# A change to a kernel

A Trainium2 kernel in raw Bass. Each change is traced through the code before it is run; then its result is given, and at the end why.

## The inputs

From the reference program:

~~~python
kernel_name = 'mk_seq_preln_d2_jaxref_r8_4b84d8'
~~~

The reference program's inputs, by name, type and shape:

~~~text
L0_attn_in_features: float32 [16, 256, 128]
L0_attn_Wq: float32 [128, 128]
L0_attn_Wk: float32 [128, 128]
L0_attn_Wv: float32 [128, 128]
L0_attn_Wo: float32 [128, 128]
L0_ffn_router_w: float32 [128, 8]
L0_ffn_router_b: float32 [8]
L0_ffn_w1: float32 [8, 128, 512]
L0_ffn_b1: float32 [8, 512]
L0_ffn_w2: float32 [8, 512, 128]
L0_ffn_b2: float32 [8, 128]
L1_attn_wq: float32 [64, 128]
L1_attn_wk: float32 [64, 128]
L1_attn_wv: float32 [64, 128]
L1_attn_wo: float32 [128, 64]
L1_ffn_w_gate: float32 [128, 8]
L1_ffn_b_gate: float32 [8]
L1_ffn_W1: float32 [8, 128, 512]
L1_ffn_b1: float32 [8, 512]
L1_ffn_W2: float32 [8, 512, 128]
L1_ffn_b2: float32 [8, 128]
~~~

## The kernel

This version passes the check below. Parts that the changes do not touch are left out, as marked.

~~~python
import concourse.bass as bass
from concourse import mybir
from concourse.alu_op_type import AluOpType as ALU
from contextlib import ExitStack
F32 = mybir.dt.float32
BF16 = mybir.dt.bfloat16
I32 = mybir.dt.int32
ACT = mybir.ActivationFunctionType
AX = mybir.AxisListType
P = 128
NSEQ, S, D = 16, 256, 128
TPS = S // P
NT = NSEQ * TPS
H, DH = 16, 8
NQ = H // 4
EPS = 1e-5
NPART = 3
E = 8
# ... lines 19 to 34 left out
def scatter_rows(nc, t, scattered, k, i):
    nc.gpsimd.indirect_dma_start(out=t["queue0"], out_offset=bass.IndirectOffsetOnAxis(ap=t["rseats"][:, k, i:i + 1], axis=0),
                                 in_=t["rxr"][:, i, k, :], in_offset=None).then_inc(scattered, 16)
def causal_attention(nc, t, dram, scratch):
# ... lines 39 to 43 left out
    x, mean, rstd = t["x"], t["mean"], t["rstd"]
    with ExitStack() as ctx:
        def sb(name, shape, dt):
            return ctx.enter_context(nc.sbuf_tensor(name, shape, dt))
        def sem(name):
            return ctx.enter_context(nc.semaphore(name))
        xn = sb("xn", [P, TPS, D], F32)
        xnT = [sb(f"xnT{i}", [D, S], F32) for i in range(NB)]
        parts = [sb(f"parts{i}", [P, 2, NPART, S], BF16) for i in range(2)]
        idle = sb("idle", [P, 1], F32)
        resid = sb("resid", [P, 2, S], F32)
        ones_row = sb("ones_row", [NPART, P], BF16)
        mx = sb("mx", [P, TPS, H], F32)
        mres = sb("mres", [P, TPS, H], F32)
        mpad = sb("mpad", [P, TPS, P], BF16)
        mparts = mpad[:, :, 0:NPART * H].rearrange("p s (a h) -> p s a h", h=H)
        mT = sb("mT", [NPART * H, S], BF16)
        pT = [sb(f"pT{u}", [P, 3 * 512], F32) for u in range(NQ)]
        oT = [sb(f"oT{i}", [P, NQ // 2, S], F32) for i in range(2)]
        rcp = sb("rcp", [P, TPS, H], F32)
        on = sb("on", [P, TPS, D], F32)
        turn = sb("turn", [P, NQ], F32)
        onT = sb("onT", [D, S], F32)
        rxr, rseats, top, filled, cst = t["rxr"], t["rseats"], t["top"], t["filled"], t["cst"]
        rxrT = [sb(f"rxrT{i}", [D, 512], F32) for i in range(2)]
        rlg, rcand, rl2, rcmax = sb("rlg", [P, 8, E], F32), sb("rcand", [P, 8, E], F32), sb("rl2", [P, 8, E], F32), sb("rcmax", [P, 8], F32)
        rpick, rplace, rposf = sb("rpick", [P, 17, E], BF16), sb("rplace", [P, 16, E], F32), sb("rposf", [P, 16], F32)
# ... lines 71 to 76 left out
        xn_ready, xnT_done, xnT_ready = sem("xn_ready"), sem("xnT_done"), sem("xnT_ready")
        qk_done, part1_ready, resid_ready = sem("qk_done"), sem("part1_ready"), sem("resid_ready")
        part2_ready, parts_ready = sem("part2_ready"), sem("parts_ready")
        parts_stored = [sem(f"parts_stored{i}") for i in range(2)]
        stack_loaded = [sem(f"stack_loaded{i}") for i in range(NB)]
        def transfers(c, r, n, k):
            return (c + (n - r)) * (k * 16 // n)
        unit_done, unit_reduced = sem("unit_done"), sem("unit_reduced")
        msplit, mparts_ready = sem("msplit"), sem("mparts_ready")
        mT_done, mT_ready, mrows_loaded = sem("mT_done"), sem("mT_ready"), sem("mrows_loaded")
        v_done, v_ready = sem("v_done"), sem("v_ready")
        scores_done, probs_ready, probs_causal, av_done, oT_ready = sem("scores_done"), sem("probs_ready"), sem("probs_causal"), sem("av_done"), sem("oT_ready")
        o_done, rcp_ready, on_ready = sem("o_done"), sem("rcp_ready"), sem("on_ready")
        onT_done, onT_ready, out_done, x_added = sem("onT_done"), sem("onT_ready"), sem("out_done"), sem("x_added")
        stats_done = sem("stats_done")
        x_early, x_rest, wqk_loaded, wvo_loaded, consts_loaded = sem("x_early"), sem("x_rest"), sem("wqk_loaded"), sem("wvo_loaded"), sem("consts_loaded")
        blank, ident_ready, ones_ready, vaug_ready, eps_ready = sem("blank"), sem("ident_ready"), sem("ones_ready"), sem("vaug_ready"), sem("eps_ready")
        ones_loaded = sem("ones_loaded")
        scaling, var_ready, std_ready = sem("scaling"), sem("var_ready"), sem("std_ready")
        stats, ntmp = t["stats"], t["ntmp"]
        r_step, r_var_ready, r_std_ready, r_xr_ready = sem("r_step"), sem("r_var_ready"), sem("r_std_ready"), sem("r_xr_ready")
        r_xrT_done, r_xrT_ready, r_both_ready = sem("r_xrT_done"), sem("r_xrT_ready"), sem("r_both_ready")
        r_lg_done, r_lg_read, r_picked, r_ranked = sem("r_lg_done"), sem("r_lg_read"), sem("r_picked"), sem("r_ranked")
        r_rank_read, r_seated, scattered = sem("r_rank_read"), sem("r_seated"), t["scattered"]
# ... lines 101 to 119 left out
        def load_keys(eng, c, r):
            for i in range(NPART):
                rows = slice(NPART * i * DH, NPART * (i + 1) * DH)
                eng.dma_start(kst[r][rows, :, :], scratch[r % 2][1].rearrange("a d h s -> (a d) (h s)")).then_inc(stack_loaded[r], 16)
        def load_queries(eng, c, r):
            for i in range(NPART):
                for a in range(NPART):
                    rows = slice((NPART * i + a) * DH, (NPART * i + a + 1) * DH)
                    eng.dma_start(qst[r][rows, :, :], scratch[r % 2][0, i].rearrange("d h s -> d (h s)")).then_inc(stack_loaded[r], 16)
        def run(eng, body, prologue, tail):
            prologue()
            for b in range(NSEQ):
                body(b, b % NB, s1=b + LEAD < NSEQ, s2=b + 1 < NSEQ, s4=b > 0)
            tail(NSEQ - 1, (NSEQ - 1) % NB)
        @block.tensor
        def _(pe):
            def transpose_x(c, r, normed):
                pe.wait_ge(xn_ready, c + 1)
# ... lines 138 to 144 left out
                for s in range(TPS):
                    last = nc.tensor.transpose(mix_ps[:, bank_of(c), s * P:(s + 1) * P], xn[:, s, :], ident[:])
                last.then_inc(xnT_done, 1)
            def turn_rows(b, g, h, pair):
# ... lines 149 to 155 left out
                if bank == 1:
                    pe.wait_ge(resid_ready, min(b + LEAD, NSEQ))
                for k in range(2):
                    last = nc.tensor.transpose(mix_ps[:, bank, S + k * P:S + (k + 1) * P], rxr[:, i + k, 0, 0:D], ident[:])
# ... lines 160 to 175 left out
                nc.tensor.matmul(out.rearrange("p j e -> p (j e)"), t["before"][:], rpick[:, 0:J + 1, :].rearrange("p j e -> p (j e)"),
                                 start=True, stop=False, skip_group_check=True)
# ... lines 178 to 226 left out
            def scores(c, r, u):
# ... lines 228 to 234 left out
                for bk in range(3):
                    keys = slice(0, P) if bk < 2 else slice(P, S)
# ... lines 237 to 261 left out
            def transpose_o(c, r):
                pe.wait_ge(oT_ready, c + 1)
                if counts(c):
                    pe.wait_ge(x_added, c)
# ... lines 266 to 269 left out
                last.then_inc(o_done, 1)
            def t_v(c):
                return c + 2 if not isinstance(c, int) else min(c + 2, NSEQ)
# ... lines 273 to 297 left out
            def body(b, r, s1=True, s2=True, s4=True):
                before, after, later = (r - 1) % NB, (r + 1) % NB, (r + LEAD) % NB
                projected = b + LEAD + 1 if s1 else NSEQ
# ... lines 301 to 357 left out
        def _(act):
            def copy_xT(c, r):
# ... lines 360 to 364 left out
                nc.scalar.copy(xnT[r][:], mix_ps[:, bank_of(c), 0:S]).then_inc(xnT_ready, 1)
            def first_part(c, r):
# ... lines 367 to 369 left out
                nc.scalar.copy(parts[r % 2][:, :, 0, :], mix_ps[:, bank_of(c), :].rearrange("p (w s) -> p w s", w=2)).then_inc(part1_ready, 1)
            def copy_mT(c, r):
# ... lines 372 to 374 left out
                nc.scalar.copy(mT[:], max_ps[:, 0, :].bitcast(BF16)[0:NPART * H, 0:S]).then_inc(mT_ready, 1)
            def exp(c, u):
# ... lines 377 to 379 left out
                nc.scalar.activation(pT[u][:], sc_ps[:].rearrange("p a s -> p (a s)"), ACT.Exp,
                                     scale=float(DH) ** -0.5).then_inc(probs_ready, 1)
            def take_oT(c, r):
                act.wait_ge(av_done, NQ * (c + 1))
                nc.scalar.copy(oT[r % 2][:].rearrange("p u s -> p (u s)"), av_ps[:]).then_inc(oT_ready, 1)
            def copy_onT(c):
# ... lines 386 to 388 left out
                nc.scalar.copy(onT[:], mix_ps[:, 0, 0:S]).then_inc(onT_ready, 1)
            def route_deviations(g):
                first, n = ROUTED[g]
                act.wait_ge(r_var_ready, g + 1)
                nc.scalar.activation(ntmp[:, 4, first:first + n], ntmp[:, 3, first:first + n], ACT.Sqrt, bias=t["eps"][:]).then_inc(r_std_ready, 1)
                nc.scalar.activation(idle[:], t["eps"][:], ACT.Exp)
            def take_rows(g, h, pair):
# ... lines 396 to 402 left out
                nc.scalar.copy(rxrT[h][:, 2 * pair * P:(2 * pair + 2) * P], mix_ps[:, 1 - pair, S:2 * S]).then_inc(r_xrT_ready, 1)
            def second_rows(g, h):
                first, n = half(g, h)
                act.wait_ge(r_xr_ready, first + n)
                nc.scalar.copy(rxr[:, first:first + n, 1, 0:D], rxr[:, first:first + n, 0, 0:D]).then_inc(r_both_ready, 1)
            def take_v(c, r):
# ... lines 409 to 412 left out
                for i in range(2):
                    nc.scalar.copy(pairs[:, :, i, (DH + 1) * i:(DH + 1) * i + DH],
                                   mix_ps[:, v_bank(c), 0:S].rearrange("p (g i d) -> p g i d", i=2, d=DH)[:, :, i, :]).then_inc(v_ready, 1)
            def standard_deviations(n, tiles):
                act.wait_ge(var_ready, n)
                nc.scalar.activation(ntmp[:, 4, tiles], ntmp[:, 3, tiles], ACT.Sqrt, bias=t["eps"][:]).then_inc(std_ready, 1)
            def prologue():
# ... lines 420 to 425 left out
                standard_deviations(1, slice(0, EARLY))
# ... lines 427 to 436 left out
                standard_deviations(2, slice(EARLY, NT))
# ... lines 438 to 474 left out
        def _(dve):
# ... lines 476 to 480 left out
            def scales(n, first, end):
                ts = slice(first, end)
                me, m2e, mo, m2o = stats[:, ts, 1], stats[:, ts, 2], stats[:, ts, 4], stats[:, ts, 5]
                dve.wait_ge(scaling, 4 * n - 3)
                nc.vector.tensor_tensor(mean[:, ts], me, mo, ALU.add)
                nc.vector.tensor_tensor(ntmp[:, 0, ts], me, mo, ALU.subtract)
                nc.vector.tensor_tensor(ntmp[:, 1, ts], m2e, m2o, ALU.add).then_inc(scaling, 1)
                dve.wait_ge(scaling, 4 * n - 2)
                nc.vector.tensor_scalar(mean[:, ts], mean[:, ts], 0.5, None, ALU.mult)
# ... lines 490 to 495 left out
                nc.vector.reciprocal(rstd[:, ts], ntmp[:, 4, ts]).then_inc(scaling, 1)
                dve.wait_ge(scaling, 4 * n)
            def normalise(c):
                if counts(c):
                    dve.wait_ge(xnT_done, c)
                for s in range(TPS):
                    i = c * TPS + s
                    last = nc.vector.tensor_scalar(xn[:, s, :], x[:, bass.ds(i, 1), :].rearrange("p a d -> p (a d)"),
                                                   mean[:, bass.ds(i, 1)], rstd[:, bass.ds(i, 1)], ALU.subtract, ALU.mult)
                last.then_inc(xn_ready, 1)
            def residual(c, r):
# ... lines 507 to 509 left out
                nc.vector.tensor_tensor(resid[:], mix_ps[:, bank_of(c), :].rearrange("p (w s) -> p w s", w=2), parts[r % 2][:, :, 0, :],
                                        ALU.subtract).then_inc(resid_ready, 1)
# ... lines 512 to 523 left out
            def split_max(c):
# ... lines 525 to 529 left out
                nc.vector.scalar_tensor_tensor(out=mres[:], in0=mx[:], scalar=-1.0, in1=mparts[:, :, 0, :],
                                               op0=ALU.mult, op1=ALU.subtract).then_inc(msplit, 1)
# ... lines 532 to 534 left out
                nc.vector.tensor_tensor(mparts[:, :, 2, :], mres[:], mparts[:, :, 1, :], ALU.subtract).then_inc(mparts_ready, 1)
            def normalise_o(c):
                dve.wait_ge(o_done, c + 1)
# ... lines 538 to 548 left out
            def add_x(c):
                dve.wait_ge(out_done, c + 1)
                xs = x[:, bass.ds(c * TPS, TPS), :].rearrange("p s d -> p (s d)")
                nc.vector.tensor_tensor(xs, mix_ps[:, 0, S:2 * S], xs, ALU.add).then_inc(x_added, 1)
                dve.wait_ge(x_added, c + 1)
# ... lines 554 to 561 left out
            def route_scales(g):
                first, n = ROUTED[g]
                ts = slice(first, first + n)
                me, m2e, mo, m2o = stats[:, ts, 1], stats[:, ts, 2], stats[:, ts, 4], stats[:, ts, 5]
                dve.wait_ge(stats_done, (first + n) // TPS)
                dve.wait_ge(xn_ready, (first + n) // TPS)
                nc.vector.tensor_tensor(mean[:, ts], me, mo, ALU.add)
                nc.vector.tensor_tensor(ntmp[:, 0, ts], me, mo, ALU.subtract)
                link(nc.vector.tensor_tensor(ntmp[:, 1, ts], m2e, m2o, ALU.add))
                nc.vector.tensor_scalar(mean[:, ts], mean[:, ts], 0.5, None, ALU.mult)
# ... lines 572 to 575 left out
            def route_inverse(g):
                first, n = ROUTED[g]
                dve.wait_ge(r_std_ready, g + 1)
                link(nc.vector.reciprocal(rstd[:, first:first + n], ntmp[:, 4, first:first + n]))
            def route_rows(g, lo, hi):
                first, n = ROUTED[g]
                for i in range(first + lo, first + min(hi, n)):
                    nc.vector.tensor_scalar(rxr[:, i, 0, 0:D], x[:, i, :], mean[:, i:i + 1], rstd[:, i:i + 1],
                                            ALU.subtract, ALU.mult).then_inc(r_xr_ready, 1)
# ... lines 585 to 631 left out
            def take_constants():
                dve.wait_ge(consts_loaded, 16 * 10)
                nc.vector.tensor_copy(t["before"][:], t["tri"][:, 0:P])
                nc.vector.tensor_copy(t["onesb"][:], t["tri"][:, P:2 * P])
                nc.vector.tensor_copy(rxr[:, :, :, D:D + 1].bitcast(I32).rearrange("p t k a -> p t (k a)"), t["ids"][:])
# ... lines 637 to 639 left out
            def prologue():
# ... lines 641 to 657 left out
                token_stats(EARLY, (EARLY + NT) // 2, 0)
                residual(2, 2)
                token_stats((EARLY + NT) // 2, NT, 1)
                scales(2, EARLY, NT)
# ... lines 662 to 667 left out
            def body(b, r, s1=True, s2=True, s4=True):
# ... lines 669 to 716 left out
                if b == NSEQ - 1:
# ... lines 718 to 730 left out
        def _(pool):
            def other_parts(c, r):
                pool.wait_ge(part2_ready, c + 1)
                nc.gpsimd.tensor_tensor(parts[r % 2][:, :, 2, :], resid[:], parts[r % 2][:, :, 1, :],
                                        ALU.subtract).then_inc(parts_ready, 1)
            def drop_future(c, u):
                pool.wait_ge(probs_ready, c * NQ + u + 1)
                nc.gpsimd.tensor_tensor(turn[:, u:u + 1], t["eps"][:], t["eps"][:], ALU.add)
# ... lines 739 to 786 left out
        def _(sp):
# ... lines 788 to 803 left out
            def prologue():
# ... lines 805 to 808 left out
                sp.dma_start(x[:, EARLY:NT, :], xv[:, EARLY:NT, :]).then_inc(x_rest, 16)
# ... lines 810 to 824 left out
            def body(b, r, s1=True, s2=True, s4=True):
# ... lines 826 to 829 left out
                if b == NSEQ - 2:
# ... lines 831 to 837 left out
CAP = NT * P
# ... lines 839 to 843 left out
def n_tiles(slots):
    return 2 * (((slots * NT * P - E) // RT + E + 1) // 2)
# ... lines 846 to 855 left out
def count_tiles(nc, t, link, whole, out):
# ... lines 857 to 860 left out
    if whole:
        link(nc.vector.scalar_tensor_tensor(out=ends[:, 0:E], in0=filled[:], scalar=float(1 - RT), in1=region, op0=ALU.add, op1=ALU.subtract))
    else:
        link(nc.vector.tensor_tensor(ends[:, 0:E], filled[:], region, ALU.subtract))
# ... lines 865 to 870 left out
def count_whole(nc, t, link, p):
    tl, taken = t["tables"][1], t["tables"][10]
    count_tiles(nc, t, link, True, tl[:, 0:E])
    if p:
        link(nc.vector.tensor_tensor(tl[:, 0:E], tl[:, 0:E], taken[:, 0:E], ALU.subtract))
    sum_tiles(nc, t, link, E)
def count_rest(nc, t, link):
    tl, taken = t["tables"][1], t["tables"][10]
    count_tiles(nc, t, link, False, tl[:, 0:E])
    link(nc.vector.tensor_tensor(tl[:, 0:E], tl[:, 0:E], taken[:, 0:E], ALU.subtract))
# ... lines 881 to 883 left out
def count_late(nc, t, link):
    tl, taken = t["tables"][1], t["tables"][10]
    count_tiles(nc, t, link, False, tl[:, E:2 * E])
    link(nc.vector.tensor_tensor(tl[:, 0:E], taken[:, E:2 * E], taken[:, 0:E], ALU.subtract))
    link(nc.vector.tensor_tensor(tl[:, E:2 * E], tl[:, E:2 * E], taken[:, E:2 * E], ALU.subtract))
    sum_tiles(nc, t, link, 2 * E)
def find_experts(nc, t, link, span, base, v, last, again):
    _, tl, ends, past, here, ef, first, _, left, _, taken, _ = t["tables"]
# ... lines 892 to 910 left out
def find_rows(nc, dve, t, link, span, base, v, last, again, tabled):
    _, _, ends, past, here, ef, first, row, left, padf, taken, upto = t["tables"]
# ... lines 913 to 916 left out
    row, left, ef, first = row[:, 0:n], left[:, 0:n], ef[:, 0:n], first[:, 0:n]
    link(nc.vector.tensor_tensor(row, tix, first, ALU.subtract))
# ... lines 919 to 923 left out
    if last:
# ... lines 925 to 928 left out
        link(nc.vector.tensor_tensor(left, left, row, ALU.subtract))
        link(nc.vector.tensor_tensor(padf[:, 0:n], seat_no.to_broadcast([P, n]), left, ALU.is_ge))
        link(nc.vector.tensor_scalar(t["pads"][:, base + 2 * i:base + 2 * j], padf[:, 0:n], float(NOWHERE), None, ALU.mult))
    else:
        link(nc.vector.tensor_scalar(upto[:, 1:E + 1], ends[:, 0:E], float(n), None, ALU.min))
        if again:
            link(nc.vector.tensor_tensor(taken[:, 0:E], taken[:, 0:E], upto[:, 1:E + 1], ALU.add))
            link(nc.vector.tensor_tensor(taken[:, 0:E], taken[:, 0:E], upto[:, 0:E], ALU.subtract))
        else:
            link(nc.vector.tensor_tensor(taken[:, 0:E], upto[:, 1:E + 1], upto[:, 0:E], ALU.subtract))
# ... lines 939 to 941 left out
SCALED = ((0, 2), (2, 2), (4, 3), (7, 4), (11, 2), (13, 3))
LATER = ((0, 8), (8, 8), (16, 6), (22, 6), (28, 4))
PIECES = ((0, 2), (2, 2), (4, 4), (8, 4), (12, 4), (16, 6), (22, 4), (26, 6))
FIRST_PIECES = 6
def scatter_choice(nc, t, j):
    nc.gpsimd.indirect_dma_start(out=t["queue1"], out_offset=bass.IndirectOffsetOnAxis(ap=t["rseats"][:, 0, j:j + 1], axis=0),
                                 in_=t["rxr"][:, j, :, :].rearrange("p k a -> p (k a)"),
                                 in_offset=None).then_inc(t["scattered1" if j < LATE else "scattered_d"], 16)
def experts(nc, t, dram, ys):
    GT = NT - LATE
    J = 2 * GT
    CUTS = ((0, 4), (4, 4), (8, GT - 8))
    W0, W1, WL = D + 1, 2 * (D + 1), D + E
    SLOT, RING = 33, YRING
    SLOTS = NSEQ + 4
    ts = slice(LATE, NT)
    pads, tidx, ident, wpack = t["pads"], t["tidx"], t["ident"], t["wpack0"]
    queue = (t["queue0"], t["queue1"])
    x, mean, rstd, stats, ntmp, top, filled, cst = (t[n] for n in ("x", "mean", "rstd", "stats", "ntmp", "top", "filled", "cst"))
    rxr, rseats, gates, loaded = t["rxr"], t["rseats"], t["gates"], t["loaded"]
# ... lines 962 to 964 left out
    with ExitStack() as ctx:
        def sb(name, shape, dt=F32):
            return ctx.enter_context(nc.sbuf_tensor(f"{name}_e", shape, dt))
        def ring(name, shape, n=2, dt=F32):
            return [sb(f"{name}{i}", shape, dt) for i in range(n)]
        def ps(name, shape):
            return ctx.enter_context(nc.psum_tensor(f"{name}_e", shape, F32))
        def sem(name):
            return ctx.enter_context(nc.semaphore(f"{name}_e"))
        xt, xT, hT, yt = ring("xt", [P, 2, W1], XRING), ring("xT", [P, 2 * RT]), ring("hT", [P, 2, FC, RT]), ring("yt", [P, 2, D], RING)
        wb = ring("wb", [P, 2, PK + D], 4)
        go = ring("go", [P, 2], RING, I32)
        back = sb("back", [P, 2, LATE, D])
        flat = back[:].rearrange("p k t d -> p (k t d)")
        xrT = [flat[:, h * 4 * P:(h + 1) * 4 * P] for h in range(3)]
        lg1, cand1, l2 = (sb(n, [P, GT, E]) for n in ("lg1", "cand1", "l2"))
        cmax1, pick1 = sb("cmax1", [P, GT]), sb("pick1", [P, J + 1, E], BF16)
        place1, posf1, gtmp = sb("place1", [P, J, E]), sb("posf1", [P, J]), sb("gtmp", [P, 3, NT])
        AT, B, BT, centre, wrc = sb("AT", [D, D]), sb("B", [D, WL]), sb("BT", [D, D]), sb("centre", [D, D]), sb("wrc", [D, E])
        xn, xnT = ring("xn", [P, TPS, D]), ring("xnT", [D, S])
        g_sb, t1, m_sb = ring("g", [D, D]), ring("t1", [D, D]), ring("m", [D, WL + E])
        shift, turn = sb("shift", [P, NT]), sb("turn", [P, 2 * len(LATER) + 1])
        terms, lg, gexp, gsum = sb("terms", [P, NT, 2 * E]), sb("lg", [P, NT, E]), sb("gexp", [P, 8, E]), sb("gsum", [P, 8])
        cand, cmax = sb("cand", [P, 8, E]), sb("cmax", [P, 8])
        pick, place, posf = sb("pick", [P, 9, E], BF16), sb("place", [P, 8, E]), sb("posf", [P, 8])
        h_ps = [ps(f"h_ps{i}", [P, 2, 512]) for i in range(2)]
        xT_ps, l_ps = ps("xT_ps", [P, 512]), ps("l_ps", [P, 512])
        y_ps = [ps(f"y_ps{i}", [P, 512]) for i in range(2)]
        ranks1 = l_ps[:, 0:(J + 1) * E].rearrange("p (j e) -> p j e", e=E)
        x_ps, g_ps, t1_ps = h_ps[1][:, 0, 0:S], h_ps[1][:, 0, S:S + D], h_ps[1][:, 0, S + D:S + 2 * D]
        m_ps = h_ps[1][:, 1, 0:WL]
        o_ps = l_ps[:, 0:TPS * (WL + E)].rearrange("p (s d) -> p s d", s=TPS)
        xt_loaded = [sem(f"xt_loaded{i}") for i in range(XRING)]
        y_stored = t["y_stored"]
        xT_done, xT_ready, w_ready, go_ready, biased = sem("xT_done"), sem("xT_ready"), sem("w_ready"), sem("go_ready"), sem("biased")
        h_done, hT_ready, y_done, y_ready, step = sem("h_done"), sem("hT_ready"), sem("y_done"), sem("y_ready"), sem("step")
        var1_ready, std1_ready = sem("var1_ready"), sem("std1_ready")
        xr1_ready, both_ready, xrT_done, xrT_ready = sem("xr1_ready"), sem("both_ready"), sem("xrT_done"), sem("xrT_ready")
        lg1_done, picked1, ranked1, seated1, gate1_exp = sem("lg1_done"), sem("picked1"), sem("ranked1"), sem("seated1"), sem("gate1_exp")
        weighed, added, combined = sem("weighed"), sem("added"), sem("combined")
# ... lines 1005 to 1011 stand in the diff
        closes = {0: 1, 2: 2, 5: 3, 9: 4, 11: 5}
        joins = {0: (3,), 1: (4,), 2: (5, 6), 3: (7, 8), 4: (9,), 5: (10,), 8: (11,), 9: (12,), 10: (13, 14), 11: (15,)}
        routed = {(first + n) // TPS: g for g, (first, n) in enumerate(LATER)}
        halves = [(g, first + h, min(4, n - h)) for g, (first, n) in enumerate(LATER) for h in range(0, n, 4)]
        def piece_of(j):
            return [c for c, (first, n) in enumerate(PIECES) if first <= j < first + n][0]
        def place_of(j):
            return j if j < LATE else j - LATE
        def rows_at(i):
            return [h for h, (g, first, n) in enumerate(halves) if sum(LATER[g]) // TPS + 2 + (first - LATER[g][0]) // 4 == i]
        def choices(i):
            return [g for g, (first, n) in enumerate(LATER) if (first + n) // TPS + 1 == i]
        def ranks_of(g):
            bank = y_ps[0] if g < 3 else h_ps[1][:, 1, 256:512]
            return bank[:, 0:(LATER[g][1] + 1) * E].rearrange("p (j e) -> p j e", e=E)
# ... lines 1027 to 1041 left out
        def _(pool):
            last_place = [pool.to_reg(2 * NT * P - 1), pool.to_reg(NT * P - 1)]
# ... lines 1044 to 1064 left out
            def scatter(g, lo, hi):
                first, n = LATER[g]
# ... lines 1067 to 1088 left out
            for g in range(1, 4):
                scatter(g, 0, LATER[g][1])
            give(NI1)
            scatter(4, 0, LATER[4][1])
# ... lines 1093 to 1097 left out
        def _(sp):
# ... lines 1099 to 1126 left out
            def store_tail(w, e):
                if w:
                    sp.wait_ge(seated, len(LATER) + 1)
# ... lines 1130 to 1133 left out
            def load_back(c):
                first, n = PIECES[c]
                if c == FIRST_PIECES:
                    sp.wait_ge(combined, NT - LATE)
# ... lines 1138 to 1161 left out
        def _(dve):
# ... lines 1163 to 1194 left out
            def late_scales():
                me, m2e, mo, m2o = (stats[:, ts, k] for k in (1, 2, 4, 5))
                nc.vector.tensor_tensor(mean[:, ts], me, mo, ALU.add)
                nc.vector.tensor_tensor(ntmp[:, 0, ts], me, mo, ALU.subtract)
                link(nc.vector.tensor_tensor(ntmp[:, 1, ts], m2e, m2o, ALU.add))
                nc.vector.tensor_scalar(mean[:, ts], mean[:, ts], 0.5, None, ALU.mult)
# ... lines 1201 to 1204 left out
            def late_rows():
                dve.wait_ge(std1_ready, 1)
                link(nc.vector.reciprocal(rstd[:, ts], ntmp[:, 4, ts]))
                for i in range(LATE, NT):
                    nc.vector.tensor_scalar(rxr[:, i, 0, 0:D], x[:, i, :], mean[:, i:i + 1], rstd[:, i:i + 1],
                                            ALU.subtract, ALU.mult).then_inc(xr1_ready, 1)
# ... lines 1211 to 1221 left out
            def choose_second():
# ... lines 1223 to 1225 left out
                nc.vector.tensor_tensor(gtmp[:, 0, :], top[:, 1, :], top[:, 0, :], ALU.subtract).then_inc(picked1, 1)
# ... lines 1227 to 1247 left out
                return last
            def scales(first, n):
                tt = slice(first, first + n)
                me, m2e, mo, m2o = stats[:, tt, 1], stats[:, tt, 2], stats[:, tt, 4], stats[:, tt, 5]
                nc.vector.tensor_tensor(mean[:, tt], me, mo, ALU.add)
                nc.vector.tensor_tensor(ntmp[:, 0, tt], me, mo, ALU.subtract)
                link(nc.vector.tensor_tensor(ntmp[:, 1, tt], m2e, m2o, ALU.add))
                nc.vector.tensor_scalar(mean[:, tt], mean[:, tt], 0.5, None, ALU.mult)
                link(nc.vector.scalar_tensor_tensor(out=ntmp[:, 2, tt], in0=ntmp[:, 0, tt], scalar=0.25, in1=ntmp[:, 0, tt],
                                                    op0=ALU.mult, op1=ALU.mult))
                nc.vector.scalar_tensor_tensor(out=ntmp[:, 3, tt], in0=ntmp[:, 1, tt], scalar=1.0 / D, in1=ntmp[:, 2, tt],
                                               op0=ALU.mult, op1=ALU.add).then_inc(var_ready, 1)
            def inverse(n, first, k):
                dve.wait_ge(std_ready, n + 1)
                link(nc.vector.reciprocal(rstd[:, first:first + k], ntmp[:, 4, first:first + k]))
            def normalise(i):
                if i >= 2:
                    dve.wait_ge(g_done, i - 1)
                for s in range(TPS):
                    j = i * TPS + s
                    last = nc.vector.tensor_scalar(xn[i % 2][:, s, :], x[:, j, :], mean[:, j:j + 1], rstd[:, j:j + 1], ALU.subtract, ALU.mult)
# ... lines 1269 to 1282 stand in the diff
                first, n = LATER[g]
                tt = slice(first, first + n)
                src, topk = lg[:, tt, :], top[:, 0, tt]
                nc.vector.scalar_tensor_tensor(out=shift[:, tt], in0=mean[:, tt], scalar=-1.0, in1=rstd[:, tt],
                                               op0=ALU.mult, op1=ALU.mult).then_inc(shift_ready, 1)
                link(nc.vector.tensor_tensor(src, src, over_e(rstd[:, tt]), ALU.mult))
                link(nc.vector.tensor_tensor(src, src, t["br1"][:].unsqueeze(1).to_broadcast([P, n, E]), ALU.add))
                link(nc.vector.reduce_max(topk, src, axis=AX.X))
                link(nc.vector.tensor_tensor(cand[:, 0:n, :], src, over_e(topk), ALU.is_equal))
                link(nc.vector.tensor_tensor(cand[:, 0:n, :], cand[:, 0:n, :], cst[:, 0:E].unsqueeze(1).to_broadcast([P, n, E]), ALU.mult))
                link(nc.vector.reduce_max(cmax[:, 0:n], cand[:, 0:n, :], axis=AX.X))
                if g:
                    dve.wait_ge(ranked, g)
                    if n < LATER[g - 1][1]:
# ... lines 1297 to 1301 left out
                nc.vector.tensor_tensor(gexp[:, 0:n, :], src, over_e(topk), ALU.subtract).then_inc(gate_in, 1)
            def gate(g):
                first, n = LATER[g]
                dve.wait_ge(gate_exp, g + 1)
                link(nc.vector.reduce_sum(gsum[:, 0:n], gexp[:, 0:n, :], axis=AX.X))
                nc.vector.reciprocal(rxr[:, first:first + n, 1, D], gsum[:, 0:n]).then_inc(gated, 1)
            def seat(g):
                first, n = LATER[g]
                ranks = ranks_of(g)
                dve.wait_ge(ranked, g + 1)
                link(nc.vector.tensor_tensor(place[:, 0:n, :], ranks[:, 0:n, :], filled[:].unsqueeze(1).to_broadcast([P, n, E]), ALU.add))
                nc.vector.tensor_tensor(filled[:], ranks[:, n, :], filled[:], ALU.add)
                link(nc.vector.tensor_tensor(place[:, 0:n, :], place[:, 0:n, :], pick[:, 0:n, :], ALU.mult))
                link(nc.vector.reduce_sum(posf[:, 0:n], place[:, 0:n, :], axis=AX.X))
                nc.vector.tensor_copy(rseats[:, 0, first:first + n], posf[:, 0:n]).then_inc(seated, 1)
                dve.wait_ge(seated, g + 1)
            def slot(i):
                if i - 1 in closes:
                    n, k = SCALED[closes[i - 1]]
                    inverse(root_closed(i - 1), TPS * n, TPS * k)
                if i + 1 < NSEQ:
                    normalise(i + 1)
                for c in joins.get(i, ()):
                    last = combine_rows(c)
                if i in closes:
                    link(last)
                    n, k = SCALED[closes[i]]
                    scales(TPS * n, TPS * k)
                for g in choices(i - 2):
                    seat(g)
                    gate(g)
                if 0 <= i - 1 < NSEQ:
                    last = add_x(i - 1)
                    if i in routed:
                        link(last)
                        dve.wait_ge(xn_ready, i)
                        join_terms(*LATER[routed[i]])
                        scales(*LATER[routed[i]])
                if i - 1 in routed:
                    inverse(root_routed(i - 1), *LATER[routed[i - 1]])
                for g in choices(i):
                    choose(g)
            def first_work(i):
# ... lines 1345 to 1363 left out
                if i == 11:
                    find_rows(nc, dve, t, link, PHASES[2], 0, 2 * E, True, True, 3)
                if i == 12:
                    nc.vector.tensor_scalar(centre[:], ident[:], -1.0 / D, None, ALU.add).then_inc(centre_ready, 1)
                    nc.vector.memset(pick[:], 0.0)
                    link(nc.vector.tensor_copy(filled[:], region))
                if i == 13:
                    set_gates()
                if i == SLOT - 3:
                    combine_rows(0)
                if i == SLOT - 2:
                    link(combine_rows(1))
                    scales(0, TPS * SCALED[0][1])
                if i == SLOT - 1:
                    combine_rows(2)
                    inverse(0, 0, TPS * SCALED[0][1])
                    normalise(0)
                if i >= SLOT:
                    slot(i - SLOT)
            def second_work(i):
                if i < 3:
                    slot(SLOTS - 3 + i)
                if i == 2:
                    nc.vector.tensor_copy(t["tails"][:], filled[:]).then_inc(seated, 1)
                    count_rest(nc, t, link)
                    find_experts(nc, t, link, SECOND[1], 2 * NI1, E, True, True)
                    find_rows(nc, dve, t, link, SECOND[1], 2 * NI1, E, True, True, 5)
            dve.wait_ge(t["packs_loaded"], 32)
            copy_w(0, experts_of(0))
            late_scales()
            copy_w(1, experts_of(1))
# ... lines 1395 to 1428 left out
        def _(act):
            def take_xT(i):
# ... lines 1431 to 1433 left out
                nc.scalar.copy(xT[i % 2][:], xT_ps[:, 0:2 * RT]).then_inc(xT_ready, 1)
            def relu(i):
# ... lines 1436 to 1438 left out
                for s in range(2):
                    act.wait_ge(h_done, i * 2 + s + 1)
                    for c in range(FC):
                        last = nc.scalar.activation(hT[i % 2][:, s, c, :], h_ps[h_bank(i)][:, s, c * RT:(c + 1) * RT],
                                                    ACT.Relu, bias=wb[i % 4][:, s, FF + c:FF + c + 1])
                    last.then_inc(hT_ready, 1)
            def take_rows(h):
                first, n = CUTS[h]
                act.wait_ge(xrT_done, h + 1)
                nc.scalar.copy(xrT[h][:, 0:n * P], l_ps[:, 0:n * P]).then_inc(xrT_ready, 1)
            def second_rows(lo, hi):
                act.wait_ge(xr1_ready, hi)
                return nc.scalar.copy(rxr[:, LATE + lo:LATE + hi, 1, 0:D], rxr[:, LATE + lo:LATE + hi, 0, 0:D])
            def prepare(function, column):
                nc.scalar.activation(turn[:, column:column + 1], t["eps"][:], function)
            def take_products():
                act.wait_ge(ab_done, 1)
                nc.scalar.copy(AT[:], l_ps[:, 0:D])
                nc.scalar.mul(B[:, 0:D], l_ps[:, D:2 * D], (3.0 / DL) ** 0.5)
                nc.scalar.mul(BT[:], l_ps[:, 2 * D:3 * D], (3.0 / DL) ** 0.5)
                for i in range(2):
                    nc.scalar.copy(m_sb[i][:, WL:WL + E], l_ps[:, 3 * D:3 * D + E])
                nc.scalar.copy(wrc[:], l_ps[:, 3 * D:3 * D + E]).then_inc(ab_ready, 1)
            def take_router():
                act.wait_ge(ab_done, 2)
                nc.scalar.copy(B[:, D:WL], l_ps[:, 3 * D + E:3 * D + 2 * E]).then_inc(ab_ready, 1)
            def weigh(c):
                for j in range(TPS * c, TPS * c + TPS):
                    act.wait_ge(loaded[piece_of(j)], 32)
                    nc.scalar.mul(back[:, 0, place_of(j), :], back[:, 0, place_of(j), :], gates[:, 0, j:j + 1]).then_inc(weighed, 1)
            def deviations(n, first, k):
                act.wait_ge(var_ready, n + 1)
                nc.scalar.activation(ntmp[:, 4, first:first + k], ntmp[:, 3, first:first + k], ACT.Sqrt, bias=t["eps"][:]).then_inc(std_ready, 1)
            def take_xg(i):
                act.wait_ge(g_done, i + 1)
                if i >= 2:
                    act.wait_ge(o_done, i - 1)
                nc.scalar.copy(xnT[i % 2][:], x_ps)
                nc.scalar.copy(g_sb[i % 2][:], g_ps).then_inc(xg_ready, 1)
            def take_m(i):
                act.wait_ge(m_done, i + 1)
                if i >= 2:
                    act.wait_ge(o_done, i - 1)
                nc.scalar.copy(m_sb[i % 2][:, 0:WL], m_ps).then_inc(m_ready, 1)
            def take_t1(i):
                act.wait_ge(t1_done, i + 1)
# ... lines 1485 to 1490 stand in the diff
                for j in range(first, first + n):
                    nc.scalar.activation(rxr[:, j, 0, 0:D], rxr[:, j, 1, 0:D], ACT.Identity, bias=shift[:, j:j + 1], scale=rstd[:, j:j + 1]).then_inc(xr_ready, 1)
            def weigh_choice(g):
                n = LATER[g][1]
                act.wait_ge(gate_in, g + 1)
                nc.scalar.activation(gexp[:, 0:n, :], gexp[:, 0:n, :], ACT.Exp).then_inc(gate_exp, 1)
            ahead = {0: (5,), 1: (6, 7), 2: (8,), 3: (9,), 4: (10,), 7: (11,), 8: (12,), 9: (13, 14), 10: (15,)}
            def slot(i):
                if i < NSEQ:
                    take_xg(i)
                if 0 <= i - 1 < NSEQ:
                    take_m(i - 1)
                if i - 1 in routed:
                    deviations(root_routed(i - 1), *LATER[routed[i - 1]])
                    if i not in closes:
                        prepare(ACT.Exp, 2 * routed[i - 1])
                for c in ahead.get(i, ()):
# ... lines 1508 to 1513 stand in the diff
                    if i - 1 in routed:
                        prepare(ACT.Exp, 2 * routed[i - 1])
                for h in rows_at(i):
                    route_rows(h)
                for g in choices(i - 1):
                    weigh_choice(g)
                    if g < len(LATER) - 1:
                        prepare(ACT.Sqrt, 2 * g + 1)
            act.wait_ge(var1_ready, 1)
            nc.scalar.activation(ntmp[:, 4, ts], ntmp[:, 3, ts], ACT.Sqrt, bias=t["eps"][:]).then_inc(std1_ready, 1)
            take_xT(0)
            for i in range(NI1):
# ... lines 1526 to 1532 left out
                if i == 5:
                    second_rows(GT // 2, GT).then_inc(both_ready, 1)
                if i == 9:
                    act.wait_ge(picked1, 2)
                    nc.scalar.activation(gtmp[:, 1, :], gtmp[:, 0, :], ACT.Exp).then_inc(gate1_exp, 1)
                    prepare(ACT.Sqrt, 2 * len(LATER))
                if i == 15:
                    take_products()
                if i == 17:
                    take_router()
                if SLOT - 4 <= i < SLOT:
                    weigh(i - (SLOT - 4))
                if i == SLOT - 2:
                    deviations(0, 0, TPS * SCALED[0][1])
                if i == SLOT - 1:
                    weigh(4)
                if i >= SLOT:
                    slot(i - SLOT)
            for i in range(NI1 - SLOT, SLOTS - 3):
                slot(i)
            take_xT(NI1)
            for i in range(NI1, NIT):
                if i + 1 < NIT:
                    take_xT(i + 1)
                relu(i)
                if i < NI1 + 3:
                    slot(SLOTS - 3 + i - NI1)
        @block.tensor
        def _(pe):
            def transpose_in(i):
                pe.wait_ge(xt_loaded[i % XRING], loads(i))
                if i:
# ... lines 1565 to 1591 left out
            def turn_rows(h):
# ... lines 1593 to 1596 left out
                for k in range(n):
                    last = nc.tensor.transpose(l_ps[:, k * P:(k + 1) * P], rxr[:, LATE + first + k, 0, 0:D], ident[:])
                last.then_inc(xrT_done, 1)
            def logits():
                pe.wait_ge(xrT_ready, len(CUTS))
                for h, (first, n) in enumerate(CUTS):
# ... lines 1603 to 1608 left out
                nc.tensor.matmul(ranks1.rearrange("p j e -> p (j e)"), t["before"][:], pick1[:].rearrange("p j e -> p (j e)"),
                                 start=True, stop=False, skip_group_check=True)
                for j in range(J):
                    last = nc.tensor.matmul(ranks1[:, j + 1:J + 1, :], t["onesb"][:],
                                            pick1[:, j:j + 1, :].to_broadcast([P, J - j, E]), start=False, stop=(j == J - 1),
                                            skip_group_check=True)
                last.then_inc(ranked1, 1)
            def products():
                pe.wait_ge(seated1, 2)
                pe.wait_ge(centre_ready, 1)
                nc.tensor.matmul(l_ps[:, 0:D], t["wkv1"][:, 0:D], t["wq1"][:], start=True, stop=True)
                nc.tensor.matmul(l_ps[:, D:2 * D], t["wkv1"][:, D:2 * D], t["wo1"][:], start=True, stop=True)
                nc.tensor.matmul(l_ps[:, 2 * D:3 * D], t["wo1"][:], t["wkv1"][:, D:2 * D], start=True, stop=True)
                nc.tensor.matmul(l_ps[:, 3 * D:3 * D + E], centre[:], t["wr1"][:], start=True, stop=True).then_inc(ab_done, 1)
            def router():
                pe.wait_ge(ab_ready, 1)
                nc.tensor.matmul(l_ps[:, 3 * D + E:3 * D + 2 * E], BT[:], wrc[:], start=True, stop=True).then_inc(ab_done, 1)
            def turn(i):
                pe.wait_ge(xn_ready, i + 1)
                if i:
                    pe.wait_ge(t1_ready, i)
                else:
                    pe.wait_ge(hT_ready, 2 * NFIRST)
                for s in range(TPS):
                    nc.tensor.transpose(x_ps[:, s * P:(s + 1) * P], xn[i % 2][:, s, :], ident[:])
                for s in range(TPS):
                    last = nc.tensor.matmul(g_ps, xn[i % 2][:, s, :], xn[i % 2][:, s, :], start=(s == 0), stop=(s == TPS - 1))
                last.then_inc(g_done, 1)
            def first_product(i):
                pe.wait_ge(xg_ready, i + 1)
                nc.tensor.matmul(t1_ps, g_sb[i % 2][:], AT[:], start=True, stop=True).then_inc(t1_done, 1)
            def second_product(i):
                pe.wait_ge(t1_ready, i + 1)
                if i:
                    pe.wait_ge(m_ready, i)
                else:
                    pe.wait_ge(ab_ready, 2)
                nc.tensor.matmul(m_ps, t1[i % 2][:], B[:], start=True, stop=True).then_inc(m_done, 1)
            def outputs(i):
# ... lines 1648 to 1653 stand in the diff
            def rank(g):
                n = LATER[g][1]
                pe.wait_ge(picked, g + 1)
                if g:
                    pe.wait_ge(seated, g)
                else:
                    pe.wait_ge(y_ready, NI1)
                out = ranks_of(g)
                nc.tensor.matmul(out.rearrange("p j e -> p (j e)"), t["before"][:], pick[:, 0:n + 1, :].rearrange("p j e -> p (j e)"),
                                 start=True, stop=False, skip_group_check=True)
                for j in range(n):
                    last = nc.tensor.matmul(out[:, j + 1:n + 1, :], t["onesb"][:], pick[:, j:j + 1, :].to_broadcast([P, n - j, E]),
                                            start=False, stop=(j == n - 1), skip_group_check=True)
                last.then_inc(ranked, 1)
            def slot_begin(i):
                if i < NSEQ:
                    turn(i)
                if 0 <= i - 1 < NSEQ:
                    second_product(i - 1)
            def slot_end(i):
                if i < NSEQ:
                    first_product(i)
                if 0 <= i - 1 < NSEQ:
# ... lines 1677 to 1719 left out
def program(nc, dram):
    ys = nc.dram_tensor("expert_rows", (2 * NT * P, D), F32).ap()
    scratch = [nc.dram_tensor(f"parts_scratch{i}", (2, NPART, DH, H, S), BF16).ap() for i in range(2)]
    with ExitStack() as ctx:
# ... lines 1724 to 1728 left out
        t["loaded"] = [ctx.enter_context(nc.semaphore(f"loaded{i}")) for i in range(8)]
# ... lines 1730 to 1732 left out
        alloc(ctx, ("x", [P, NT, D], F32), ("stats", [P, NT, 6], F32), ("mean", [P, NT], F32), ("rstd", [P, NT], F32),
              ("ntmp", [P, 5, NT], F32), ("eps", [P, 1], F32), ("ident", [P, P], F32), ("identb", [P, P], BF16),
              ("wr0", [D, E], F32), ("br0", [P, E], F32), ("wr1", [D, E], F32), ("br1", [P, E], F32),
              ("cst", [P, NCST], F32), ("ids", [P, NT, 2], I32), ("tri", [P, 2 * P], F32), ("before", [P, P], BF16), ("onesb", [P, P], BF16),
              ("wq1", [DL, D], F32), ("wkv1", [DL, 2 * D], F32), ("wo1", [DL, D], F32),
              ("gates", [P, 2, NT], F32), ("pads", [P, 2 * NIT], I32), ("tidx", [P, 2, 2 * NIT], I32), ("tails", [P, E], I32), ("nothing", [P, 2 * (D + 1)], F32),
              ("rxr", [P, NT, 2, D + 1], F32), ("rseats", [P, 2, NT], mybir.dt.uint32), ("top", [P, 2, NT], F32), ("filled", [P, E], F32), ("wpack0", [P, E, PK + D], F32))
        t["tables"] = [ctx.enter_context(nc.sbuf_tensor(f"tiles{n}", [P] + shape, F32)) for n, shape in enumerate(
            ([E, NTHR], [2 * E], [2 * E], [NI1, 2 * E], [NI1, 2 * E], *([NI1],) * 5, [2 * E], [E + 1]))]
        with ExitStack() as c1:
# ... lines 1743 to 1745 left out
            for k, name in enumerate(("qst", "kst")):
# ... lines 1747 to 1751 left out
def kernel(**inputs):
# ... lines 1753 to 1770 left out
    arrays = {
        "x": lay(x.reshape(NT * P, D)),
# ... lines 1773 to 1782 left out
        "ids": lay(_np.arange(2)[None, None, :] * (NT * P) + _np.arange(NT)[None, :, None] * P + _np.arange(P)[:, None, None]).astype(_np.int32),
# ... lines 1784 to 1786 left out
    dram["out"] = nc.dram_tensor("out_x", (NT * P, D), F32, kind="ExternalOutput").ap()
# ... lines 1788 to 1790 left out
~~~

## The check

Each version is built for the chip and then run in the instruction-level simulator with its race detector on. The run must end, and the outputs must be finite and agree with the reference within bounds. A version can fail by a data race, a semaphore race, a deadlock, NaN or inf, wrong values, a read of memory that it has not written, or a refusal by the build. The simulator fills memory that was never written with NaN and refuses most reads of bytes that still belong to an earlier tile.

## Change 1, to the kernel above

~~~diff
--- before.py
+++ after.py
@@ -1005,7 +1005,7 @@
         var_ready, std_ready, shift_ready = sem("var_ready"), sem("std_ready"), sem("shift_ready")
         centre_ready, ab_done, ab_ready = sem("centre_ready"), sem("ab_done"), sem("ab_ready")
         xn_ready, g_done, xg_ready, t1_done, t1_ready = sem("xn_ready"), sem("g_done"), sem("xg_ready"), sem("t1_done"), sem("t1_ready")
-        m_done, m_ready, o_done, x_added = sem("m_done"), sem("m_ready"), sem("o_done"), sem("x_added")
+        m_done, m_ready, o_done, x_added, terms_taken = sem("m_done"), sem("m_ready"), sem("o_done"), sem("x_added"), sem("terms_taken")
         xr_ready, picked, ranked, seated = sem("xr_ready"), sem("picked"), sem("ranked"), sem("seated")
         gate_in, gate_exp, gated = sem("gate_in"), sem("gate_exp"), sem("gated")
         block = ctx.enter_context(nc.Block(no_gpsimd_drain=True))
@@ -1269,14 +1269,14 @@
                 last.then_inc(xn_ready, 1)
             def add_x(i):
                 dve.wait_ge(o_done, i + 1)
-                nc.vector.tensor_tensor(rxr[:, i * TPS:(i + 1) * TPS, 1, 0:D], o_ps[:, :, 0:D], x[:, i * TPS:(i + 1) * TPS, :], ALU.add)
-                nc.vector.tensor_copy(terms[:, i * TPS:(i + 1) * TPS, :], o_ps[:, :, D:WL + E]).then_inc(x_added, 1)
+                nc.vector.tensor_tensor(rxr[:, i * TPS:(i + 1) * TPS, 1, 0:D], o_ps[:, :, 0:D], x[:, i * TPS:(i + 1) * TPS, :], ALU.add).then_inc(x_added, 1)
                 dve.wait_ge(x_added, i + 1)
                 for j in range(i * TPS, (i + 1) * TPS):
                     last = nc.vector.bn_stats(stats[:, j, :], rxr[:, j, 1, 0:D])
                 return last
             def join_terms(first, n):
                 tt = slice(first, first + n)
+                dve.wait_ge(terms_taken, (first + n) // TPS)
                 link(nc.vector.tensor_tensor(lg[:, tt, :], terms[:, tt, E:2 * E], over_e(ntmp[:, 4, tt]), ALU.mult))
                 nc.vector.tensor_tensor(lg[:, tt, :], lg[:, tt, :], terms[:, tt, 0:E], ALU.add)
             def choose(g):
@@ -1485,6 +1485,9 @@
                 if i >= 2:
                     act.wait_ge(m_done, i - 1)
                 nc.scalar.copy(t1[i % 2][:], t1_ps).then_inc(t1_ready, 1)
+            def take_terms(i):
+                act.wait_ge(o_done, i + 1)
+                nc.scalar.copy(terms[:, i * TPS:(i + 1) * TPS, :], o_ps[:, :, D:WL + E]).then_inc(terms_taken, 1)
             def route_rows(h):
                 g, first, n = halves[h]
                 act.wait_ge(shift_ready, g + 1)
@@ -1508,6 +1511,8 @@
                     weigh(c)
                 if i < NSEQ:
                     take_t1(i)
+                if 0 <= i - 1 < NSEQ:
+                    take_terms(i - 1)
                 if i in closes:
                     n, k = SCALED[closes[i]]
                     deviations(root_closed(i), TPS * n, TPS * k)
@@ -1648,6 +1653,7 @@
                 pe.wait_ge(m_ready, i + 1)
                 if i:
                     pe.wait_ge(x_added, i)
+                    pe.wait_ge(terms_taken, i)
                 for s in range(TPS):
                     last = nc.tensor.matmul(o_ps[:, s, :], xnT[i % 2][:, s * P:(s + 1) * P], m_sb[i % 2][:], start=True, stop=True)
                 last.then_inc(o_done, 1)
~~~

### Trace

1. Hunks in order.
- Hunk 1 adds the semaphore `terms_taken`.
- Hunk 2, DVE `add_x`: the `tensor_copy` of `o_ps[:, :, D:WL + E]` into `terms` is removed, and `x_added` moves onto the add that reads `o_ps[:, :, 0:D]`. `join_terms` gains `dve.wait_ge(terms_taken, (first + n) // TPS)`.
- Hunk 3, ACT: new `take_terms(i)` waits `o_done >= i + 1`, copies `o_ps[:, :, D:WL + E]` into `terms`, and increments `terms_taken`.
- Hunk 4, ACT `slot(i)`: `take_terms(i - 1)` is called after `take_t1(i)`.
- Hunk 5, PE `outputs(i)`: also waits `terms_taken >= i` when `i` is nonzero.

2. Layout. `l_ps = ps("l_ps", [P, 512])` is fp32, 2048 bytes per partition, one bank. WL = 128 + 8 = 136, so a row of `o_ps` has WL + E = 144 columns and `o_ps` covers columns 0:288 of `l_ps`. DVE reads columns 0:128 and 144:272. ACT now reads columns 128:144 and 272:288. The columns are disjoint, the bank is the same, and both reads span all 128 partitions, so all four quadrants.

3. Legality. ScalarE may read PSUM and write SBUF, both sides fp32, shapes [128, 2, 16] against `terms` [P, NT, 2 * E] sliced to two tiles. One more semaphore is a small addition; the total cannot be formed from the printed lines. The operand itself is legal.

4. Are the ACT and DVE reads of that bank ordered? For sequence k, ACT waits `act.wait_ge(o_done, i + 1)` and DVE waits `dve.wait_ge(o_done, i + 1)`, both on the value k + 1 raised by `last.then_inc(o_done, 1)` in `outputs(k)`. Both calls sit in slot k + 1. `take_terms` has no wait on `x_added`, and `add_x` has no wait on `terms_taken`.

5. Indirect order, first trip k = 0, slot 1. Before `take_terms(0)` ACT waits on `g_done` 2, `m_done` 1, `loaded` and `t1_done` 2. Apart from `loaded`, these trace back to DVE through `xn_ready` 2, from `normalise(1)` in DVE slot 0, which precedes `add_x(0)` in slot 1. So nothing puts ACT after the add. Before `add_x(0)` DVE runs `normalise(2)`, which waits `g_done` 1, the `inverse` for `closes[0]`, which waits on `std_ready` from ACT slot 0, and `combine_rows(4)`. The body of `combine_rows` is left out; the `weigh(4)` that scales those rows is issued before ACT slot 0, ahead of `take_terms(0)`. No printed line puts DVE after the copy.

6. Middle and last trips. For k = 7, slot 8, `routed` is {4: 0, 8: 1, 11: 2, 14: 3, 16: 4}. DVE issues `add_x(7)` first and only afterwards waits `terms_taken >= 16 // 2 = 8` in `join_terms`, so the wait comes after the add it would have to guard. For k = 15, slot 16, the same holds with `terms_taken >= 32 // 2 = 16`. Every trip has the unordered pair.

7. Does a read against a read at other columns count? The Trainium skill, page "PSUM — Partial Sum Buffer", states that two different engines on one bank and quadrant at once raise `PSUM_COLLISION`, ScalarE read with VectorE read included, whether the bytes are the same or disjoint columns, and that colliding readers mostly get wrong data. It says to guard by bank and quadrant, not by address. Before the change DVE alone read this bank in these slots. The pair in step 4 is a PSUM bank conflict.

8. PE overwriting `o_ps`. `outputs(k + 1)` waits `x_added >= k + 1`, now raised by the add itself, and `terms_taken >= k + 1`, raised by the k + 1-th copy. Both readers finish before the next matmul, which closes this one.

9. Same-engine read in `add_x`. `dve.wait_ge(x_added, i + 1)` still stands between the add that writes `rxr[:, ..., 1, 0:D]` and `bn_stats`, with the increment on the writer. That order holds.

10. `terms` written before read. Group (0, 8) needs sequences 0 to 3 and waits for 4; (16, 6) needs up to sequence 10 and waits for 11; (28, 4) waits for 16. `take_terms` runs for i - 1 = 0 to 15, giving 16 single increments from one engine, so each wait has one meaning. Each `terms` slice has one writer here.

11. Cycles. `take_terms(k)` needs `outputs(k)`, which needs `m_ready` k + 1 (ACT earlier in slot k + 1), `x_added` k (DVE slot k) and `terms_taken` k (ACT slot k). `join_terms` in DVE slot 4 needs ACT slot 4 to reach `take_terms(3)`; `take_t1(4)` needs `normalise(4)` from DVE slot 3, and `deviations` for routed groups waits one slot later. ACT's `deviations` for `closes` follows the copy. The tail of PE `slot_end` and the expert loop are left out; the printed waits form no cycle.

12. Weighing. Counts, operand legality and overwrite guards close. The one fault is the ACT copy and the DVE add reading the single `l_ps` bank with no semaphore between them, present from sequence 0 on every trip. The forecast is a data race reported as a PSUM bank conflict between `take_terms(0)` and `add_x(0)`.

Verdict before the run: it fails with a data race (chance of passing: 10 in 100).

### Result

The version failed with a data race.

~~~text
PsumBankConflict: PSUM bank conflict (core 0): Activation READ(l_ps_e) and the earlier DVE READ(l_ps_e) both use PSUM bank 5, partitions 0-31, and nothing orders them: the earlier instruction is DVE instruction #866 and engine Activation is only synchronized with DVE instructions through #856.
Prior Instruction I-9503 : DVE TensorTensor wait:S[o_done_e]>=1 out=[dt.float32@rxr_set+129:[[8256, 128], [258, 2], [1, 128]]] in=[dt.float32@l_ps_e_set:[[512, 128], [144, 2], [1, 128]], dt.float32@x_set:[[4096, 128], [1, 256]]] op=AluOpType.add  update:S[x_added_e]++1
Current Instruction I-11538 : ACT TensorCopy wait:S[o_done_e]>=1 out=[dt.float32@terms_e_set:[[512, 128], [1, 32]]] in=[dt.float32@l_ps_e_set+128:[[512, 128], [144, 2], [1, 16]]]  update:S[terms_taken_e]++1
~~~

## Trying a fix

Steps 4 and 7 found it. DVE #866 is `add_x(0)`, the ACT TensorCopy is `take_terms(0)`; both wait only `o_done` >= 1 and read bank 5. DVE must wait for `terms_taken`: every earlier wait in that ACT slot needs no later DVE work.

~~~diff
--- before.py
+++ after.py
@@ -1270,4 +1270,5 @@
             def add_x(i):
                 dve.wait_ge(o_done, i + 1)
+                dve.wait_ge(terms_taken, i + 1)
                 nc.vector.tensor_tensor(rxr[:, i * TPS:(i + 1) * TPS, 1, 0:D], o_ps[:, :, 0:D], x[:, i * TPS:(i + 1) * TPS, :], ALU.add).then_inc(x_added, 1)
                 dve.wait_ge(x_added, i + 1)
~~~

`take_terms(k)` is the only source of count k + 1, so each DVE add follows the copy of its sequence, and PE already waits for both readers. The new risk is a cycle: before the copy, ACT slot k + 1 needs `t1_done`, `var_ready` and `loaded`. The first two come from earlier DVE slots or from PE before `outputs(k)`; the loads rest partly on left-out lines. A second bank conflict hidden by the first remains possible but unlikely. Chance of passing: 90 in 100.

The patched version passed the check.

The pass confirms that one wait on `terms_taken` orders the two reads on all 16 sequences, without deadlock or a second fault; the patched version was not run on a chip. It cures the fault and gives up the overlap of copy and add; each add now also waits for the ACT work issued before its copy, such as `take_t1(k + 1)`. The words "DVE must wait for `terms_taken`" are stricter than the rule: a wait of ACT for `x_added` >= i + 1 before the copy would order the two reads as well (not run). The cause's "every earlier wait in that ACT slot needs no later DVE work" rests partly on left-out lines: those behind `loaded`, the tail of PE `slot_end` and the expert loop.

## Why change 1 failed

The deciding rule is in the Trainium skill, page "PSUM — Partial Sum Buffer": two engines may not use one bank and quadrant at once, reads against reads and disjoint columns included. Before the change both reads were DVE instructions, so one engine alone read the bank between `o_done` and `x_added`.

A chip would be harmed when the two reads overlap: the page reports `PSUM_COLLISION`, status 1004, and mostly wrong data for colliding readers (not run for this kernel).

The trace in hindsight. Steps 4 and 7 decided it and hold, and the message confirms the columns of step 2. Step 5 rested on the left-out body of `combine_rows`; the message settles that it gives no order on the first trip. Step 11 rested on the left-out tail of PE `slot_end` and the expert loop; the patched version ran to the end with one more DVE wait on ACT, so no cycle stands there. The claim of step 6 for later trips was not shown by itself, because the failing run stopped at sequence 0. The trace named no second fault, and none appeared.

To carry over. When a PSUM read moves to another engine in raw Bass, list every engine that touches the same bank and quadrant between the producer's increment and the next matmul. A shared wait on the producer does not order two readers on different engines, and disjoint columns do not separate them: one reader has to be ordered after the other, or use another bank or quadrant.
